# A change to a kernel

A Trainium2 kernel in raw Bass. Each change is traced through the code before it is run; then its result is given, and at the end why.

## The inputs

From the reference program:

~~~python
kernel_name = 'mk_cond_seq_d2_seqx_r4_5a461b'
~~~

The reference program's inputs, by name, type and shape:

~~~text
x: float32 [2, 1024, 256]
itok_B_0_7: int32 [2]
condB_safetyscore: float32 [2]
L0_cond_Wi: float32 [8, 256, 1024]
L0_cond_bi: float32 [8, 1024]
L0_cond_Wo: float32 [8, 1024, 256]
L0_cond_bo: float32 [8, 256]
L0_cond_gamma: float32 [8, 256]
L0_cond_beta: float32 [8, 256]
L1_cond_U: float32 [256, 32]
L1_cond_V: float32 [256, 32]
L1_cond_safety_bias: float32 [256]
L1_cond_gate_w1: float32 [64, 256]
L1_cond_gate_b1: float32 [64]
L1_cond_gate_w2: float32 [1, 64]
L1_cond_gate_b2: float32 [1]
L1_cond_resp_w: float32 [256, 32]
L1_cond_resp_b: float32 [256]
~~~

## The kernel

This version passes the check below.

~~~python
from contextlib import ExitStack
import concourse.bass as bass
from concourse import mybir
P = 128
F32 = mybir.dt.float32
F32R = mybir.dt.float32r
I32 = mybir.dt.int32
ALU = mybir.AluOpType
ACT = mybir.ActivationFunctionType
AX_X = mybir.AxisListType.X
B, S, H = 2, 1024, 256
E, F = 8, 1024
R = 32
GH = 64
BT = 512
NB = B * S // BT
BPS = NB // B
TB = BT // P
TPS = S // P
NT = B * TPS
KH = H // P
NI = F // P
WC = 4
UPB = 3
HFS = 5
GROUPS = tuple((b * TB, TB) for b in range(NB - 1)) + ((NT - 4, 2), (NT - 2, 2))
PROJ_ORDER = (0, 1, 3, 2, 4)
RESP_ORDER = (0, 2, 4, 6, NT - 4, NT - 8, NT - 6, NT - 2)
LN_EPS = 1e-12
GS_EPS = 1e-8
def cond_seq_kernel(nc, x, itok, score, Wi, bi, Wo, bo, gamma, beta, U, V, safety_bias,
                    gate_w1, gate_b1, gate_w2, gate_b2, resp_w, resp_b, out):
    x_v = x.rearrange("b (n p) h -> p (b n) h", p=P)
    out_v = out.rearrange("b (n p) h -> p (b n) h", p=P)
    Wi_rows = Wi.rearrange("e h i -> (e h) i")
    Wo_rows = Wo.rearrange("e i h -> (e i) h")
    bi_rows = bi.rearrange("e (a p) -> (e a) p", p=P)
    with ExitStack() as ctx:
        def sb(name, shape, dt=F32):
            return ctx.enter_context(nc.sbuf_tensor(name, shape, dt))
        def bank(name):
            return ctx.enter_context(nc.psum_tensor(name, [P, 512], F32))
        def sem(name):
            return ctx.enter_context(nc.semaphore(name))
        xr = sb("xr", [P, NT, H])
        xT_hi = sb("xT_hi", [P, 2, KH, BT], F32R)
        xT_lo = sb("xT_lo", [P, 2, KH, BT], F32R)
        wi_raw = sb("wi_raw", [P, KH, F])
        wo_raw = sb("wo_raw", [P, NI, H])
        wi_hi = sb("wi_hi", [P, B, KH, F], F32R)
        wi_lo = sb("wi_lo", [P, B, KH, F], F32R)
        wo_hi = sb("wo_hi", [P, B, NI, H], F32R)
        wo_lo = sb("wo_lo", [P, B, NI, H], F32R)
        hf = sb("hf", [P, HFS, BT])
        h_hi = sb("h_hi", [P, NI, BT], F32R)
        h_lo = sb("h_lo", [P, NI, BT], F32R)
        hsT = sb("hsT", [P, NB, KH, BT])
        hs_sum = sb("hs_sum", [P, len(GROUPS), KH])
        rows3 = sb("rows3", [1, B, 3, H])
        bc3 = sb("bc3", [P, B, 3, H])
        bi_sb = sb("bi_sb", [B * NI, P])
        biT = sb("biT", [P, B * NI])
        bn6 = sb("bn6", [P, NT, 6])
        mv = sb("mv", [P, NT, 2])
        ve = sb("ve", [P, NT])
        rstd = sb("rstd", [P, NT])
        idx = sb("idx", [1, B], I32)
        ident = sb("ident", [P, P])
        below = sb("below", [P, P])
        half_neg = sb("half_neg", [P, 1])
        half_pos = sb("half_pos", [P, 1])
        neg_two = sb("neg_two", [P, 1])
        UV = sb("UV", [P, 2, KH, R])
        rw = sb("rw", [P, KH, R])
        UT = sb("UT", [R, H])
        rwT = sb("rwT", [R, H])
        mask = sb("mask", [2 * R, R])
        eye2 = sb("eye2", [2 * R, R])
        gram = sb("gram", [2 * R, R])
        gs = sb("gs", [2 * R, 2 * R])
        gs_row = sb("gs_row", [2 * R, 2, 2 * R])
        gs_n = sb("gs_n", [2 * R, R])
        gs_ne = sb("gs_ne", [2 * R, R])
        gs_f = sb("gs_f", [2 * R, R])
        ones = sb("ones", [P, 1])
        scaled = sb("scaled", [P, 2, H])
        gs_c = sb("gs_c", [2 * R, R])
        gs_d = sb("gs_d", [2 * R, R])
        gs_dn = sb("gs_dn", [2 * R, 1])
        gs_rn = sb("gs_rn", [2 * R, 1])
        Ln = sb("Ln", [2 * R, R])
        LnT = sb("LnT", [2 * R, R])
        gw_sb = sb("gw_sb", [2 * R, R])
        uo_top = sb("uo_top", [R, R])
        urep = sb("urep", [P, KH, 3, R])
        vtv = sb("vtv", [R, 3, R])
        ur = sb("ur", [R, H])
        g_hi = sb("g_hi", [P, H], F32R)
        resp_rhs = sb("resp_rhs", [P, H], F32R)
        bias_raw = sb("bias_raw", [P, H])
        row_w = sb("row_w", [P, 1])
        row_m = sb("row_m", [P, 1])
        row_t = sb("row_t", [P, 2])
        proj = sb("proj", [P, NT * P], F32R)
        w1_sb = sb("w1_sb", [GH, H])
        w1T = sb("w1T", [P, KH, GH])
        b1c = sb("b1c", [GH, 1])
        w2c = sb("w2c", [GH, 1])
        w2rep = sb("w2rep", [GH, P])
        b2c = sb("b2c", [P, 1])
        b2h = sb("b2h", [P, 1])
        sc_sb = sb("sc_sb", [P, B])
        mod_t = sb("mod_t", [P, B])
        mod_s = sb("mod_s", [P, B])
        h1 = sb("h1", [GH, B])
        act_t = sb("act_t", [P, B])
        act_s = sb("act_s", [P, B])
        strength = sb("strength", [P, B])
        up = [bank(f"up{i}") for i in range(UPB)]
        dn = [bank(f"dn{i}") for i in range(2)]
        tp = [bank(f"tp{i}") for i in range(2)]
        misc = bank("misc")
        idx_in = sem("idx_in")
        x_in = [sem(f"x_in{i}") for i in range(NB)]
        wi_in = [sem(f"wi_in{i}") for i in range(WC + 1)]
        wo_in = [sem(f"wo_in{i}") for i in range(B)]
        bi_in = sem("bi_in")
        rows_in = [sem(f"rows_in{i}") for i in range(B)]
        uv_in = sem("uv_in")
        rw_in = sem("rw_in")
        gate_in = sem("gate_in")
        bias_in = sem("bias_in")
        out_done = sem("out_done")
        consts = sem("consts")
        gram_pe = sem("gram_pe")
        setup_pe = sem("setup_pe")
        setup_act = sem("setup_act")
        weights_done = sem("weights_done")
        rows_act = sem("rows_act")
        gate_act = sem("gate_act")
        gate_dve = sem("gate_dve")
        tx_done = sem("tx_done")
        tx_hi = sem("tx_hi")
        tx_lo = sem("tx_lo")
        th_done = sem("th_done")
        th_out = sem("th_out")
        wi0_hi = sem("wi0_hi")
        wi0_lo = sem("wi0_lo")
        wo0_hi = sem("wo0_hi")
        wo0_lo_d = sem("wo0_lo_d")
        wo0_lo_p = sem("wo0_lo_p")
        w1_hi = sem("w1_hi")
        wi1_lo = sem("wi1_lo")
        wi1_lo_p = sem("wi1_lo_p")
        wo1_lo = sem("wo1_lo")
        wo1_lo_p = sem("wo1_lo_p")
        up_done = sem("up_done")
        gelu_done = sem("gelu_done")
        hlo_done = sem("hlo_done")
        down_done = sem("down_done")
        r_done = sem("r_done")
        bc_done = sem("bc_done")
        xb_done = sem("xb_done")
        bn_done = sem("bn_done")
        mv_done = sem("mv_done")
        stat_done = sem("stat_done")
        rstd_done = sem("rstd_done")
        y_done = sem("y_done")
        hs_done = sem("hs_done")
        key_done = sem("key_done")
        row_done = sem("row_done")
        f_done = sem("f_done")
        gsu_done = sem("gsu_done")
        norms_in = sem("norms_in")
        norm_done = sem("norm_done")
        alg_pe = sem("alg_pe")
        alg_dve = sem("alg_dve")
        rhs_dve = sem("rhs_dve")
        pj_done = sem("pj_done")
        pj_hi = sem("pj_hi")
        pj_lo = sem("pj_lo")
        z_done = sem("z_done")
        g_act = sem("g_act")
        str_done = sem("str_done")
        sum_pe = sem("sum_pe")
        sum_dve = sem("sum_dve")
        fin_pe = sem("fin_pe")
        fin_dve = sem("fin_dve")
        fin_act = sem("fin_act")
        fin_pool = sem("fin_pool")
        dve_seq = sem("dve_seq")
        pool_seq = sem("pool_seq")
        block = ctx.enter_context(nc.Block())
        WCUT = F // WC
        KCUT = NI // WC
        WD = 2
        POOL_CHUNK = 3
        resp_banks = [up[2], misc, up[2], misc, up[2], dn[0], dn[1], tp[1]]
        POOL_PAIR = len(RESP_ORDER) - 2
        sum_banks = [tp[1], dn[1]]
        WARM = 9
        GS_UNITS = ((0, 2, 4, 7), (1, 3, 5, 7), (1, 3, 5, 7), (0, 2, 4, 6))
        gs_places = [(0, "start", 0)]
        for blk in range(NB):
            gs_places += [(blk, "up", it) for it in GS_UNITS[blk]]
            gs_places += [(blk, "turn", 0)] + [(blk, "down", t) for t in range(TB)]
        gs_at = {place: i for i, place in enumerate(gs_places) if i < R}
        def wi_cut(t, b, c):
            return t[:, b, :, c * WCUT:(c + 1) * WCUT]
        def wo_cut(t, b, c):
            return t[:, b, c * KCUT:(c + 1) * KCUT, :]
        @block.sync
        def _(sp):
            sp.dma_start(idx[:], itok.rearrange("(a n) -> a n", a=1)).then_inc(idx_in, 16)
            sp.dma_start(xr[:, 0:TB, :], x_v[:, 0:TB, :]).then_inc(x_in[0], 16)
            sp.dma_start(UV[:, 0, :, :], U.rearrange("(k p) r -> p k r", p=P)).then_inc(uv_in, 16)
            sp.wait_ge(idx_in, 16)
            e = [sp.value_load(idx[0:1, 0:1], min_val=0, max_val=E - 1)]
            def wi_of(b):
                return Wi_rows[bass.ds(e[b] * H, H), :].rearrange("(k p) i -> p k i", p=P)
            def wo_of(b):
                return Wo_rows[bass.ds(e[b] * F, F), :].rearrange("(k p) h -> p k h", p=P)
            def rows_of(b):
                for j, src in enumerate((bo, gamma, beta)):
                    sp.dma_start(rows3[0:1, b, j, :], src[bass.ds(e[b], 1), :]).then_inc(rows_in[b], 16)
            for c in range(WC):
                cut = slice(c * WCUT, (c + 1) * WCUT)
                sp.dma_start(wi_raw[:, :, cut], wi_of(0)[:, :, cut]).then_inc(wi_in[c], 16)
                if c == 0:
                    e += [sp.value_load(idx[0:1, b:b + 1], min_val=0, max_val=E - 1) for b in range(1, B)]
                    for b in range(B):
                        sp.dma_start(bi_sb[b * NI:(b + 1) * NI, :],
                                     bi_rows[bass.ds(e[b] * NI, NI), :]).then_inc(bi_in, 16)
            rows_of(0)
            sp.dma_start(wo_raw[:], wo_of(0)).then_inc(wo_in[0], 16)
            sp.dma_start(xr[:, TB:2 * TB, :], x_v[:, TB:2 * TB, :]).then_inc(x_in[1], 16)
            sp.dma_start(w1_sb[:], gate_w1).then_inc(gate_in, 16)
            sp.dma_start(b1c[:], gate_b1.rearrange("(n a) -> n a", a=1)).then_inc(gate_in, 16)
            sp.dma_start(w2c[:], gate_w2.rearrange("a n -> n a")).then_inc(gate_in, 16)
            sp.dma_start(b2c[:], gate_b2.rearrange("(a n) -> a n", a=1).to_broadcast([P, 1])).then_inc(gate_in, 16)
            sp.dma_start(sc_sb[:], score.rearrange("(a n) -> a n", a=1).to_broadcast([P, B])).then_inc(gate_in, 16)
            sp.dma_start(rw[:], resp_w.rearrange("(k p) r -> p k r", p=P)).then_inc(rw_in, 16)
            rows_of(1)
            sp.wait_ge(consts, 3)
            for j, src in enumerate((resp_b, safety_bias, resp_b, safety_bias)):
                sp.dma_start(bias_raw[96 + j:97 + j, :],
                             src.rearrange("(a n) -> a n", a=1)).then_inc(bias_in, 16)
            sp.wait_ge(wi0_hi, WC)
            sp.wait_ge(wi0_lo, WC)
            sp.dma_start(wi_raw[:], wi_of(1)).then_inc(wi_in[WC], 16)
            for i in range(2, NB):
                sp.dma_start(xr[:, i * TB:(i + 1) * TB, :],
                             x_v[:, i * TB:(i + 1) * TB, :]).then_inc(x_in[i], 16)
            sp.wait_ge(wo0_hi, WC)
            sp.wait_ge(wo0_lo_d, WD)
            sp.wait_ge(wo0_lo_p, WC - WD)
            sp.dma_start(wo_raw[:], wo_of(1)).then_inc(wo_in[1], 16)
            for j, d in enumerate(RESP_ORDER):
                if j == POOL_PAIR:
                    sp.wait_ge(fin_pool, 1)
                else:
                    sp.wait_ge(fin_dve, j + 1 - (j > POOL_PAIR))
                sp.dma_start(out_v[:, d:d + 2, :], xr[:, d:d + 2, :]).then_inc(out_done, 16)
            n = 16 * len(RESP_ORDER)
            sp.wait_ge(out_done, n)
        @block.gpsimd
        def _(pool):
            g = nc.gpsimd
            count = {}
            def finish(ins, done=pool_seq):
                count[done.name] = count.get(done.name, 0) + 1
                ins.then_inc(done, 1)
                pool.wait_ge(done, count[done.name])
            finish(g.memset(ident[:], 0.0))
            finish(g.affine_select(out=ident[:], in_=ident[:], compare_op=ALU.not_equal, fill=1.0, base=0,
                                   pattern=[[-1, P]], channel_multiplier=1), consts)
            finish(g.memset(below[:], 1.0))
            finish(g.affine_select(out=below[:], in_=below[:], compare_op=ALU.is_gt, fill=0.0, base=0,
                                   pattern=[[-1, P]], channel_multiplier=1), consts)
            finish(g.memset(half_pos[:], 0.5))
            finish(g.memset(ones[:], 1.0))
            finish(g.memset(half_neg[:], -0.5))
            finish(g.memset(neg_two[:], -2.0))
            finish(g.memset(bias_raw[:], 0.0), consts)
            def gs_factor(i):
                pool.wait_ge(row_done, i + 1)
                d = gs_row[:, i % 2, i:i + 1]
                last = i == R - 1
                finish(g.tensor_tensor(gs_n[:, i:i + 1], d, half_pos[0:2 * R, :], ALU.pow))
                finish(g.tensor_scalar(gs_ne[:, i:i + 1], gs_n[:, i:i + 1], GS_EPS, None, ALU.add),
                       norms_in if last else pool_seq)
                if not last:
                    finish(g.tensor_tensor(gs_f[:, i:i + 1], gs_ne[:, i:i + 1], neg_two[0:2 * R, :],
                                           ALU.pow), f_done)
            def wo_lo_part(b, c, hi_done, n, done):
                pool.wait_ge(hi_done, n)
                finish(g.tensor_tensor(wo_cut(wo_lo, b, c), wo_raw[:, c * KCUT:(c + 1) * KCUT, :],
                                       wo_cut(wo_hi, b, c).bitcast(F32), ALU.subtract), done)
            def wi_lo_part():
                c = POOL_CHUNK
                pool.wait_ge(w1_hi, c + 1)
                finish(g.tensor_tensor(wi_cut(wi_lo, 1, c), wi_raw[:, :, c * WCUT:(c + 1) * WCUT],
                                       wi_cut(wi_hi, 1, c).bitcast(F32), ALU.subtract), wi1_lo_p)
            def spread_rows(b):
                pool.wait_ge(rows_in[b], 48)
                finish(g.partition_broadcast(bc3[:, b, :, :].rearrange("p j h -> p (j h)"),
                                             rows3[0:1, b, :, :].rearrange("p j h -> p (j h)")), bc_done)
            def add_bo(d):
                if d % TB == 0:
                    pool.wait_ge(tx_done, KH * (d // TB + 1))
                finish(g.tensor_tensor(xr[:, d, :], xr[:, d, :], bc3[:, d // TPS, 0, :], ALU.add), xb_done)
            def inv_std(d):
                pool.wait_ge(stat_done, d + 1)
                finish(g.tensor_tensor(rstd[:, d:d + 1], ve[:, d:d + 1], half_neg[:], ALU.pow), rstd_done)
            def gs_next(blk, phase, n):
                i = gs_at.get((blk, phase, n), R)
                if i + 1 < R:
                    gs_factor(i + 1)
            gs_factor(0)
            gs_next(0, "start", 0)
            spread_rows(0)
            for blk in range(NB):
                if blk == 1:
                    wi_lo_part()
                if blk == BPS:
                    wo_lo_part(1, POOL_CHUNK, w1_hi, WC + POOL_CHUNK + 1, wo1_lo_p)
                for it in range(NI):
                    gs_next(blk, "up", it)
                    if blk == 0:
                        if it == 0:
                            add_bo(0)
                        elif it in (3, 5):
                            c = (it - 3) // 2
                            wo_lo_part(0, c, wo0_hi, c + 1, wo0_lo_p)
                        elif it == 6:
                            add_bo(1)
                            add_bo(2)
                        elif it == 7:
                            add_bo(3)
                    elif it % 2 == 1:
                        add_bo(blk * TB + it // 2)
                gs_next(blk, "turn", 0)
                for t in range(TB):
                    if t == TB - 1:
                        inv_std(blk * TB + t)
                    gs_next(blk, "down", t)
                    if t < TB - 1:
                        inv_std(blk * TB + t)
                    if blk == BPS - 1 and t == 0:
                        spread_rows(1)
            d = RESP_ORDER[POOL_PAIR]
            pool.wait_ge(fin_act, 1)
            finish(g.tensor_tensor(xr[:, d:d + 2, :], scaled[:], xr[:, d:d + 2, :], ALU.add), fin_pool)
        @block.scalar
        def _(act):
            act.wait_ge(consts, 1)
            nc.scalar.activation(act_t[:, 0:1], ident[:, 0:1], ACT.Gelu)
            act.dma_start(UV[:, 1, :, :], V.rearrange("(k p) r -> p k r", p=P)).then_inc(uv_in, 16)
            def tx_evac(blk, k):
                act.wait_ge(tx_done, KH * blk + k + 1)
                nc.scalar.activation(xT_hi[:, blk % 2, k, :], tp[k][:], ACT.Copy).then_inc(tx_hi, 1)
            def th_evac(g):
                d, n = GROUPS[g]
                blk, t = divmod(d, TB)
                o = hsT[:, blk, :, t * P:(t + n) * P]
                if g == len(GROUPS) - 1:
                    act.wait_ge(th_done, KH * g + 1)
                    nc.scalar.activation(o, tp[0][:, 0:KH * n * P].rearrange("p (k t) -> p k t", k=KH),
                                         ACT.Copy).then_inc(th_out, 1)
                    return
                for k in range(KH):
                    act.wait_ge(th_done, KH * g + k + 1)
                    nc.scalar.activation(o[:, k, :], tp[k][:, 0:n * P], ACT.Copy,
                                         accum_out=hs_sum[:, g, k:k + 1]).then_inc(th_out, 1)
            def gelu(u):
                blk, it = divmod(u, NI)
                b = blk // BPS
                act.wait_ge(up_done, u + 1)
                if u >= HFS:
                    act.wait_ge(hlo_done, u - HFS + 1)
                bias = biT[:, b * NI + it:b * NI + it + 1]
                nc.scalar.activation(hf[:, u % HFS, :], up[u % UPB][:], ACT.Gelu, bias=bias)
                nc.scalar.activation(h_hi[:, it, :], up[u % UPB][:], ACT.Gelu, bias=bias)\
                  .then_inc(gelu_done, 1)
            def w1_part(n):
                m, c = divmod(n, WC)
                if m == 0:
                    act.wait_ge(wi_in[WC], 16)
                    o, raw = wi_cut(wi_hi, 1, c), wi_raw[:, :, c * WCUT:(c + 1) * WCUT]
                else:
                    act.wait_ge(wo_in[1], 16)
                    o, raw = wo_cut(wo_hi, 1, c), wo_raw[:, c * KCUT:(c + 1) * KCUT, :]
                nc.scalar.activation(o, raw, ACT.Copy).then_inc(w1_hi, 1)
            def proj_hi(j):
                d, n = GROUPS[PROJ_ORDER[j]]
                act.wait_ge(pj_done, j + 1)
                nc.scalar.activation(proj[0:96, d * P:(d + n) * P], up[j % 2][0:96, 0:n * P],
                                     ACT.Copy).then_inc(pj_hi, 1)
            def gate_relu(b):
                act.wait_ge(z_done, 2 * b + 1)
                nc.scalar.activation(h1[:, b:b + 1], misc[0:GH, 4:5], ACT.Relu, bias=b1c[:],
                                     scale=1.0 / S).then_inc(g_act, 1)
            def gate_tanh(b):
                act.wait_ge(z_done, 2 * b + 2)
                nc.scalar.activation(act_t[:, b:b + 1], misc[:, 8:9], ACT.Tanh, bias=b2h[:],
                                     scale=0.5).then_inc(g_act, 1)
            def w0_part(c):
                act.wait_ge(wi_in[c], 16)
                nc.scalar.activation(wi_cut(wi_hi, 0, c), wi_raw[:, :, c * WCUT:(c + 1) * WCUT],
                                     ACT.Copy).then_inc(wi0_hi, 1)
            tx_evac(0, 0)
            w0_part(0)
            tx_evac(0, 1)
            w0_part(1)
            act.wait_ge(setup_pe, 1)
            nc.scalar.activation(biT[:], misc[:, 0:B * NI], ACT.Copy).then_inc(setup_act, 1)
            w0_part(2)
            act.wait_ge(setup_act, 1)
            for blk in range(NB):
                for it in range(NI):
                    gelu(blk * NI + it)
                    if blk == 0 and it + 3 < WC:
                        w0_part(it + 3)
                if blk + 1 < NB:
                    for k in range(KH):
                        tx_evac(blk + 1, k)
                if blk < BPS:
                    for c in range(WC):
                        w1_part(blk * WC + c)
                if blk == 0:
                    act.wait_ge(gate_in, 80)
                    nc.scalar.activation(mod_t[:], sc_sb[:], ACT.Tanh, scale=0.5).then_inc(gate_act, 1)
                    act.wait_ge(setup_pe, 2)
                    nc.scalar.activation(w1T[:].rearrange("p k n -> p (k n)"), misc[:, 0:KH * GH],
                                         ACT.Copy).then_inc(setup_act, 1)
                    act.wait_ge(setup_pe, 3)
                    nc.scalar.activation(UT[:], misc[0:R, 0:H], ACT.Copy)
                    nc.scalar.activation(rwT[:], misc[0:R, H:2 * H], ACT.Copy).then_inc(setup_act, 1)
                if blk == 1:
                    act.wait_ge(weights_done, 1)
                    for i in range(NB):
                        last = nc.scalar.activation(proj[96:P, i * BT:(i + 1) * BT],
                                                    row_w[96:P, :].to_broadcast([R, BT]), ACT.Copy)
                    last.then_inc(rows_act, 1)
                if blk == NB - 1:
                    proj_hi(0)
                if blk >= 1:
                    th_evac(blk - 1)
                if blk == 2:
                    act.wait_ge(gate_dve, 1)
                    gate_relu(0)
                    gate_tanh(0)
            proj_hi(1)
            th_evac(3)
            proj_hi(2)
            proj_hi(3)
            gate_relu(1)
            th_evac(4)
            gate_tanh(1)
            act.wait_ge(fin_pe, POOL_PAIR + 1)
            act.wait_ge(str_done, 2)
            nc.scalar.activation(scaled[:].rearrange("p t h -> p (t h)"), resp_banks[POOL_PAIR][:],
                                 ACT.Copy, scale=strength[:, 1:2]).then_inc(fin_act, 1)
            proj_hi(4)
        @block.vector
        def _(dve):
            v = nc.vector
            seq = [0]
            def link(ins):
                seq[0] += 1
                ins.then_inc(dve_seq, 1)
                dve.wait_ge(dve_seq, seq[0])
            def tx_rest(blk, k):
                dve.wait_ge(tx_hi, KH * blk + k + 1)
                v.tensor_tensor(xT_lo[:, blk % 2, k, :], tp[k][:],
                                xT_hi[:, blk % 2, k, :].bitcast(F32), ALU.subtract).then_inc(tx_lo, 1)
            def wi_rest(b, c, done):
                v.tensor_tensor(wi_cut(wi_lo, b, c), wi_raw[:, :, c * WCUT:(c + 1) * WCUT],
                                wi_cut(wi_hi, b, c).bitcast(F32), ALU.subtract).then_inc(done, 1)
            def wo_rest(b, c, done):
                v.tensor_tensor(wo_cut(wo_lo, b, c), wo_raw[:, c * KCUT:(c + 1) * KCUT, :],
                                wo_cut(wo_hi, b, c).bitcast(F32), ALU.subtract).then_inc(done, 1)
            def w1_rest(n):
                m, c = divmod(n, WC)
                dve.wait_ge(w1_hi, n + 1)
                (wi_rest, wo_rest)[m](1, c, (wi1_lo, wo1_lo)[m])
            def gs_spread(i):
                if i < R:
                    if i > 0:
                        dve.wait_ge(gsu_done, i)
                    v.stream_shuffle(gs_row[:, i % 2, i:], gs[:, i:], [i] * R).then_inc(row_done, 1)
            def gs_keys(i):
                if i + 1 < R:
                    dve.wait_ge(f_done, i + 1)
                    v.scalar_tensor_tensor(out=gs_c[:, i:i + 1], in0=gs[:, i:i + 1],
                                           scalar=gs_f[:, i:i + 1], in1=mask[:, i:i + 1],
                                           op0=ALU.mult, op1=ALU.mult).then_inc(key_done, 1)
            def gs_eliminate(i):
                if i + 1 < R:
                    cols = slice(i + 1, R + i + 1)
                    dve.wait_ge(key_done, i + 1)
                    v.scalar_tensor_tensor(out=gs[:, cols], in0=gs_row[:, i % 2, cols],
                                           scalar=gs_c[:, i:i + 1], in1=gs[:, cols],
                                           op0=ALU.mult, op1=ALU.subtract, reverse1=True)\
                     .then_inc(gsu_done, 1)
            def gs_step(i):
                gs_keys(i)
                gs_eliminate(i)
                gs_spread(i + 1)
            def h_low(u):
                dve.wait_ge(gelu_done, u + 1)
                v.tensor_tensor(h_lo[:, u % NI, :], hf[:, u % HFS, :],
                                h_hi[:, u % NI, :].bitcast(F32), ALU.subtract).then_inc(hlo_done, 1)
            def ln_sum(d):
                dve.wait_ge(xb_done, d + 1)
                dve.wait_ge(down_done, d + 1)
                v.tensor_tensor(xr[:, d, :], dn[d % 2][:, 0:H], xr[:, d, :], ALU.add).then_inc(r_done, 1)
            def ln_partial(d):
                dve.wait_ge(r_done, d + 1)
                v.bn_stats(bn6[:, d, :], xr[:, d, :]).then_inc(bn_done, 1)
            def ln_moments(d):
                dve.wait_ge(bn_done, d + 1)
                v.bn_aggr(mv[:, d, :], bn6[:, d, :]).then_inc(mv_done, 1)
            def ln_guard(d):
                dve.wait_ge(mv_done, d + 1)
                v.tensor_scalar(ve[:, d:d + 1], mv[:, d, 1:2], LN_EPS, None, ALU.add).then_inc(stat_done, 1)
            def ln_gamma(d):
                dve.wait_ge(mv_done, d + 1)
                v.scalar_tensor_tensor(out=xr[:, d, :], in0=xr[:, d, :], scalar=mv[:, d, 0:1],
                                       in1=bc3[:, d // TPS, 1, :], op0=ALU.subtract, op1=ALU.mult)\
                 .then_inc(y_done, 1)
            def ln_beta(d):
                dve.wait_ge(y_done, d + 1)
                dve.wait_ge(rstd_done, d + 1)
                v.scalar_tensor_tensor(out=xr[:, d, :], in0=xr[:, d, :], scalar=rstd[:, d:d + 1],
                                       in1=bc3[:, d // TPS, 2, :], op0=ALU.mult, op1=ALU.add)\
                 .then_inc(hs_done, 1)
            def proj_rest(j):
                d, n = GROUPS[PROJ_ORDER[j]]
                o = proj[64:96, d * P:(d + n) * P]
                dve.wait_ge(pj_hi, j + 1)
                v.tensor_tensor(o, up[j % 2][64:96, 0:n * P], o.bitcast(F32), ALU.subtract)\
                 .then_inc(pj_lo, 1)
            def gate_strength(b):
                dve.wait_ge(g_act, 2 * b + 2)
                link(v.tensor_scalar(act_s[:, b:b + 1], act_t[:, b:b + 1], 0.5, 0.5, ALU.mult, ALU.add))
                v.tensor_tensor(strength[:, b:b + 1], act_s[:, b:b + 1], mod_s[:, b:b + 1], ALU.mult)\
                 .then_inc(str_done, 1)
                dve.wait_ge(str_done, b + 1)
            def final(j):
                d = RESP_ORDER[j]
                dve.wait_ge(fin_pe, j + 1)
                tiles = xr[:, d:d + 2, :].rearrange("p t h -> p (t h)")
                v.scalar_tensor_tensor(out=tiles, in0=resp_banks[j][:],
                                       scalar=strength[:, d // TPS:d // TPS + 1], in1=tiles,
                                       op0=ALU.mult, op1=ALU.add).then_inc(fin_dve, 1)
            dve.wait_ge(consts, 2)
            for q in range(2):
                rows = slice(q * R, (q + 1) * R)
                v.tensor_copy(mask[rows, :], below[rows, rows])
                v.tensor_copy(eye2[rows, :], ident[rows, rows])
                v.tensor_copy(gs[rows, R:2 * R], ident[rows, rows])
            link(v.tensor_tensor(row_t[96:P, 0:1], ident[96:P, 96:97], ident[96:P, 97:98], ALU.add))
            link(v.tensor_tensor(row_m[96:P, :], ident[96:P, 98:99], ident[96:P, 99:100], ALU.add))
            v.tensor_tensor(row_w[96:P, :], row_t[96:P, 0:1], row_m[96:P, :], ALU.subtract)\
             .then_inc(weights_done, 1)
            dve.wait_ge(gram_pe, 1)
            v.tensor_copy(gram[:], dn[0][0:2 * R, 0:R])
            link(v.tensor_copy(gs[:, 0:R], dn[0][0:2 * R, 0:R]))
            gs_spread(0)
            tx_rest(0, 0)
            dve.wait_ge(wi0_hi, 1)
            wi_rest(0, 0, wi0_lo)
            tx_rest(0, 1)
            gs_step(0)
            for c in (1, 2):
                dve.wait_ge(wi0_hi, c + 1)
                wi_rest(0, c, wi0_lo)
            for blk in range(NB):
                for it in range(NI):
                    u = blk * NI + it
                    if blk == 0 and 2 <= it < 2 + WC:
                        if it == 2:
                            dve.wait_ge(wo_in[0], 16)
                        c = it - 2
                        v.tensor_copy(wo_cut(wo_hi, 0, c), wo_raw[:, c * KCUT:(c + 1) * KCUT, :])\
                         .then_inc(wo0_hi, 1)
                    h_low(u)
                    if blk == 0 and it + 3 < WC:
                        dve.wait_ge(wi0_hi, it + 4)
                        wi_rest(0, it + 3, wi0_lo)
                    if blk == 0 and it >= NI - WD:
                        c = it - NI + WC
                        dve.wait_ge(wo0_hi, c + 1)
                        wo_rest(0, c, wo0_lo_d)
                    if (blk, "up", it) in gs_at:
                        gs_step(gs_at[blk, "up", it])
                    if blk >= 1 and it == 1:
                        ln_beta(blk * TB - 1)
                    if blk in (1, BPS) and it == 2:
                        w1_rest((blk - 1) * WC + POOL_CHUNK - 1)
                    if blk == NB - 1 and it == NI - 2:
                        dve.wait_ge(norms_in, 1)
                        v.tensor_tensor(gs_d[:], gs_ne[:], eye2[:], ALU.mult).then_inc(norm_done, 1)
                    if blk == NB - 1 and it == NI - 1:
                        dve.wait_ge(norm_done, 1)
                        v.reduce_sum(gs_dn[:], gs_d[:], axis=AX_X).then_inc(norm_done, 1)
                        dve.wait_ge(norm_done, 2)
                        v.reciprocal(gs_rn[:], gs_dn[:]).then_inc(norm_done, 1)
                        dve.wait_ge(norm_done, 3)
                        v.tensor_scalar(Ln[:], gs[:, R:2 * R], gs_rn[:], None, ALU.mult)\
                         .then_inc(norm_done, 1)
                        dve.wait_ge(norm_done, 4)
                        v.transpose(LnT[:], Ln[:]).then_inc(alg_dve, 1)
                if blk + 1 < NB:
                    for k in range(KH):
                        tx_rest(blk + 1, k)
                if (blk, "turn", 0) in gs_at:
                    gs_step(gs_at[blk, "turn", 0])
                for t in range(TB):
                    d = blk * TB + t
                    step = gs_at.get((blk, "down", t), R)
                    if blk == 3 and t == 0:
                        dve.wait_ge(alg_pe, 1)
                        v.tensor_copy(gw_sb[R:2 * R, :], up[2][R:2 * R, 0:R])
                        v.tensor_copy(uo_top[:], misc[0:R, 0:R]).then_inc(alg_dve, 1)
                        uo = misc[:, 0:KH * R].rearrange("p (k r) -> p k r", k=KH)
                        for k in range(KH):
                            last = v.tensor_copy(urep[:, k, :, :],
                                                 uo[:, k, :].unsqueeze(1).to_broadcast([P, 3, R]))
                        last.then_inc(alg_dve, 1)
                    if blk == 3 and t == 1:
                        dve.wait_ge(alg_pe, 2)
                        v.tensor_copy(vtv[:], up[2][0:R, 0:R].unsqueeze(1).to_broadcast([R, 3, R]))
                        v.tensor_copy(ur[:], misc[0:R, 0:H]).then_inc(alg_dve, 1)
                        dve.wait_ge(alg_pe, 3)
                        link(v.tensor_copy(g_hi[0:96, :], misc[0:96, 0:H]))
                        v.tensor_copy(resp_rhs[0:R, :], g_hi[0:R, :].bitcast(F32))
                        v.tensor_copy(resp_rhs[2 * R:3 * R, :], g_hi[2 * R:3 * R, :].bitcast(F32))
                        v.tensor_tensor(resp_rhs[R:2 * R, :], misc[R:2 * R, 0:H],
                                        g_hi[R:2 * R, :].bitcast(F32), ALU.subtract).then_inc(rhs_dve, 1)
                    if blk == 3 and t >= 2:
                        final(2 * t - 4)
                        final(2 * t - 3)
                    if blk == 3 and t >= 1:
                        proj_rest(t - 1)
                    ln_sum(d)
                    gs_keys(step)
                    ln_partial(d)
                    gs_eliminate(step)
                    ln_moments(d)
                    gs_spread(step + 1)
                    if blk < 3 and t >= 1:
                        ln_beta(d - 1)
                    ln_guard(d)
                    ln_gamma(d)
                    if blk == 3:
                        ln_beta(d)
                    if blk < BPS and 1 <= t < POOL_CHUNK:
                        w1_rest(blk * WC + t - 1)
                    if blk == 2 and t == 2:
                        dve.wait_ge(bias_in, 64)
                        link(v.tensor_copy(g_hi[96:P, :], bias_raw[96:P, :]))
                        v.scalar_tensor_tensor(out=resp_rhs[96:P, :], in0=bias_raw[96:P, :],
                                               scalar=row_m[96:P, :], in1=g_hi[96:P, :].bitcast(F32),
                                               op0=ALU.mult, op1=ALU.subtract, reverse1=True)
                if blk == 0:
                    dve.wait_ge(gate_act, 1)
                    v.tensor_scalar(b2h[:], b2c[:], 0.5, None, ALU.mult)
                    v.tensor_copy(w2rep[:], w2c[:].to_broadcast([GH, P]))
                    v.tensor_scalar(mod_s[:], mod_t[:], 0.5, 0.5, ALU.mult, ALU.add).then_inc(gate_dve, 1)
                if blk == 2:
                    gate_strength(0)
            dve.wait_ge(sum_pe, 1)
            for k in range(KH):
                v.tensor_copy(hs_sum[:, len(GROUPS) - 1, k:k + 1], sum_banks[k][:, 0:1]).then_inc(sum_dve, 1)
            proj_rest(3)
            gate_strength(1)
            final(4)
            final(5)
            proj_rest(4)
            final(7)
        @block.tensor
        def _(pe):
            def keep_warm(n):
                for _ in range(n):
                    nc.tensor.matmul(up[0][:, 0:P], ident[:], ident[:], start=True, stop=True)
            def x_transposes(blk, k):
                pe.wait_ge(x_in[blk], 16)
                if blk in (1, 2):
                    pe.wait_ge(tx_lo, KH * (blk - 1) + k + 1)
                elif blk >= 3:
                    pe.wait_ge(th_out, KH * (blk - 3) + k + 1)
                for t in range(TB):
                    last = nc.tensor.transpose(tp[k][:, t * P:(t + 1) * P],
                                               xr[:, blk * TB + t, k * P:(k + 1) * P], ident[:])
                last.then_inc(tx_done, 1)
            def hs_transposes(g):
                d, n = GROUPS[g]
                pe.wait_ge(hs_done, d + n)
                for k in range(KH):
                    if g + 2 < NB:
                        pe.wait_ge(tx_lo, KH * (g + 2) + k + 1)
                    else:
                        pe.wait_ge(th_out, KH * (g - 1) + k + 1)
                    for t in range(n):
                        last = nc.tensor.transpose(tp[k][:, t * P:(t + 1) * P],
                                                   xr[:, d + t, k * P:(k + 1) * P], ident[:])
                    last.then_inc(th_done, 1)
            def last_transposes(t):
                d, n = GROUPS[-1]
                pe.wait_ge(hs_done, d + t + 1)
                pe.wait_ge(th_out, KH * (len(GROUPS) - 1))
                for k in range(KH):
                    last = nc.tensor.transpose(tp[0][:, (k * n + t) * P:(k * n + t + 1) * P],
                                               xr[:, d + t, k * P:(k + 1) * P], ident[:])
                if t == n - 1:
                    last.then_inc(th_done, 1)
            def up_unit(u):
                blk, it = divmod(u, NI)
                b, s = blk // BPS, blk % 2
                if u >= UPB:
                    pe.wait_ge(gelu_done, u - UPB + 1)
                cut = slice(it * P, (it + 1) * P)
                hh, hl, lh = (wi_hi, xT_hi), (wi_hi, xT_lo), (wi_lo, xT_hi)
                order = [(0, hh), (0, hl), (1, hh), (0, lh), (1, lh), (1, hl)]
                for n, (k, (w, xs)) in enumerate(order):
                    if it == 0:
                        pe.wait_ge(tx_lo if xs is xT_lo else tx_hi, KH * blk + k + 1)
                    if blk == 0 and k == 0 and xs is xT_hi:
                        pe.wait_ge(wi0_lo if w is wi_lo else wi0_hi, it * WC // NI + 1)
                    if blk == BPS and it == 0 and n == 0:
                        pe.wait_ge(wi1_lo, POOL_CHUNK)
                        pe.wait_ge(wi1_lo_p, WC - POOL_CHUNK)
                    last = nc.tensor.matmul(up[u % UPB][:], w[:, b, k, cut], xs[:, s, k, :],
                                            start=(n == 0), stop=(n == len(order) - 1))
                last.then_inc(up_done, 1)
            def down_tile(d):
                blk, t = divmod(d, TB)
                b = blk // BPS
                if d >= 2:
                    pe.wait_ge(r_done, d - 1)
                cut = slice(t * P, (t + 1) * P)
                new_wo = t == 0 and blk in (0, BPS)
                parts = [(h_hi, wo_hi), (h_lo, wo_hi), (h_hi, wo_lo)] if t == 0 and blk == 0 else \
                        [(h_hi, wo_hi), (h_hi, wo_lo), (h_lo, wo_hi)]
                if t == 0:
                    order = [(k, part) for part in parts[:2] for k in range(NI - 1)] \
                        + [(NI - 1, part) for part in parts[:2]] + [(k, parts[2]) for k in range(NI)]
                else:
                    order = [(k, part) for k in range(NI) for part in parts]
                for n, (k, (h, w)) in enumerate(order):
                    if t == 0:
                        pe.wait_ge(hlo_done if h is h_lo else gelu_done, blk * NI + k + 1)
                    if new_wo:
                        c = k // KCUT
                        if w is wo_hi and blk == 0:
                            pe.wait_ge(wo0_hi, c + 1)
                        elif w is wo_hi:
                            pe.wait_ge(w1_hi, WC + c + 1)
                        elif blk == BPS and c < POOL_CHUNK:
                            pe.wait_ge(wo1_lo, c + 1)
                        elif blk == BPS:
                            pe.wait_ge(wo1_lo_p, 1)
                        elif c < WC - WD:
                            pe.wait_ge(wo0_lo_p, c + 1)
                        else:
                            pe.wait_ge(wo0_lo_d, c + 1 - (WC - WD))
                    last = nc.tensor.matmul(dn[d % 2][:, 0:H], h[:, k, cut], w[:, b, k, :],
                                            start=(n == 0), stop=(n == len(order) - 1))
                    if blk >= 1 and (t, n) == (1, 12):
                        hs_transposes(blk - 1)
                    if blk == 3:
                        beside(t, n)
                last.then_inc(down_done, 1)
            def beside(t, n):
                if (t, n) == (1, 3):
                    pe.wait_ge(alg_dve, 1)
                    pe.wait_ge(setup_act, 3)
                    pe.wait_ge(gelu_done, NB * NI)
                    nc.tensor.matmul(up[2][R:2 * R, 0:R], gram[R:2 * R, :], LnT[R:2 * R, :],
                                     start=True, stop=True)
                    for j in range(KH):
                        small = nc.tensor.matmul(misc[:, j * R:(j + 1) * R], UT[:, j * P:(j + 1) * P],
                                                 LnT[0:R, :], start=True, stop=True)
                    small.then_inc(alg_pe, 1)
                if (t, n) == (1, 9):
                    pe.wait_ge(alg_dve, 3)
                    nc.tensor.matmul(up[2][0:R, 0:R], LnT[R:2 * R, :], gw_sb[R:2 * R, :],
                                     start=True, stop=True)
                    nc.tensor.matmul(misc[0:R, 0:H], uo_top[:], rwT[:], start=True, stop=True)\
                      .then_inc(alg_pe, 1)
                if (t, n) == (1, 15):
                    pe.wait_ge(alg_dve, 4)
                    nc.tensor.matmul(misc[0:96, 0:H], vtv[:].rearrange("p j r -> p (j r)"), ur[:],
                                     start=True, stop=True).then_inc(alg_pe, 1)
                if (t, n) == (1, 10):
                    project(0)
                if (t, n) == (2, 12):
                    response(0)
                    response(1)
                    project(1)
                if (t, n) == (3, 0):
                    hs_transposes(3)
                if (t, n) == (3, 8):
                    response(2)
                    response(3)
                if (t, n) == (3, 16):
                    project(2)
            def project(j):
                g = PROJ_ORDER[j]
                d, n = GROUPS[g]
                blk, t = divmod(d, TB)
                if j >= 2:
                    pe.wait_ge(pj_lo, j - 1)
                pe.wait_ge(gelu_done, NB * NI)
                pe.wait_ge(th_out, KH * (g + 1) if g < len(GROUPS) - 1 else KH * g + 1)
                for k in range(KH):
                    last = nc.tensor.matmul(up[j % 2][0:96, 0:n * P],
                                            urep[:, k, :, :].rearrange("p j r -> p (j r)"),
                                            hsT[:, blk, k, t * P:(t + n) * P],
                                            start=(k == 0), stop=(k == KH - 1))
                last.then_inc(pj_done, 1)
            def last_sums(t):
                d, n = GROUPS[-1]
                pe.wait_ge(hs_done, d + t + 1)
                if t == 0:
                    pe.wait_ge(th_out, KH * (len(GROUPS) - 1))
                    pe.wait_ge(r_done, NT)
                for k in range(KH):
                    last = nc.tensor.matmul(sum_banks[k][:, 0:1], xr[:, d + t, k * P:(k + 1) * P],
                                            ones[:], start=(t == 0), stop=(t == n - 1))
                if t == n - 1:
                    last.then_inc(sum_pe, 1)
            def gate_hidden(b, last_group):
                groups = (range(BPS), range(BPS, len(GROUPS)))[b]
                if b == 0:
                    pe.wait_ge(th_out, KH * BPS)
                elif last_group:
                    pe.wait_ge(sum_dve, KH)
                else:
                    pe.wait_ge(th_out, KH * (len(GROUPS) - 1))
                    pe.wait_ge(fin_dve, 4)
                for g in groups[-1:] if last_group else groups[:-1]:
                    for k in range(KH):
                        last = nc.tensor.matmul(misc[0:GH, 4:5], w1T[:, k, :], hs_sum[:, g, k:k + 1],
                                                start=(g == groups[0] and k == 0),
                                                stop=(g == groups[-1] and k == KH - 1))
                if last_group:
                    last.then_inc(z_done, 1)
            def gate_out(b):
                pe.wait_ge(g_act, 2 * b + 1)
                nc.tensor.matmul(misc[:, 8:9], w2rep[:], h1[:, b:b + 1], start=True, stop=True)\
                  .then_inc(z_done, 1)
            def response(j):
                d = RESP_ORDER[j]
                group = [g for g, (first, n) in enumerate(GROUPS) if first <= d < first + n][0]
                pe.wait_ge(pj_lo, PROJ_ORDER.index(group) + 1)
                if j == 0:
                    pe.wait_ge(rhs_dve, 1)
                    pe.wait_ge(rows_act, 1)
                if 2 <= j < 5:
                    pe.wait_ge(fin_dve, j - 1)
                elif j == 5:
                    pe.wait_ge(r_done, NT - 1)
                elif j > 5:
                    pe.wait_ge(sum_dve, KH)
                for t in range(2):
                    last = nc.tensor.matmul(resp_banks[j][:, t * H:(t + 1) * H],
                                            proj[:, (d + t) * P:(d + t + 1) * P],
                                            resp_rhs[:], start=True, stop=True)
                last.then_inc(fin_pe, 1)
            pe.wait_ge(consts, 1)
            keep_warm(WARM)
            x_transposes(0, 0)
            pe.wait_ge(uv_in, 32)
            for m in range(2):
                for k in range(KH):
                    last = nc.tensor.matmul(dn[0][m * R:(m + 1) * R, 0:R], UV[:, m, k, :], UV[:, m, k, :],
                                            start=(k == 0), stop=(k == KH - 1))
            last.then_inc(gram_pe, 1)
            x_transposes(0, 1)
            pe.wait_ge(bi_in, 32)
            nc.tensor.transpose(misc[:, 0:B * NI], bi_sb[:], ident[0:B * NI, 0:B * NI])\
              .then_inc(setup_pe, 1)
            for blk in range(NB):
                for it in range(NI):
                    up_unit(blk * NI + it)
                if blk + 1 < NB:
                    for k in range(KH):
                        x_transposes(blk + 1, k)
                for t in range(TB):
                    if blk == 0 and t == 1:
                        pe.wait_ge(gate_in, 80)
                        pe.wait_ge(setup_act, 1)
                        for k in range(KH):
                            last = nc.tensor.transpose(misc[:, k * GH:(k + 1) * GH],
                                                       w1_sb[:, k * P:(k + 1) * P], ident[0:GH, 0:GH])
                        last.then_inc(setup_pe, 1)
                    if blk == 0 and t == 2:
                        pe.wait_ge(rw_in, 16)
                        pe.wait_ge(setup_act, 2)
                        for k in range(KH):
                            nc.tensor.transpose(misc[0:R, k * P:(k + 1) * P], UV[:, 0, k, :], ident[:])
                        for k in range(KH):
                            last = nc.tensor.transpose(misc[0:R, H + k * P:H + (k + 1) * P],
                                                       rw[:, k, :], ident[:])
                        last.then_inc(setup_pe, 1)
                    if blk == 2 and t == 2:
                        pe.wait_ge(gate_dve, 1)
                        gate_hidden(0, False)
                        gate_hidden(0, True)
                    if blk == 2 and t == 3:
                        gate_out(0)
                    down_tile(blk * TB + t)
            project(3)
            response(4)
            last_transposes(0)
            last_sums(0)
            gate_hidden(1, False)
            last_sums(1)
            last_transposes(1)
            gate_hidden(1, True)
            pe.wait_ge(pj_lo, 3)
            keep_warm(2)
            gate_out(1)
            response(5)
            response(6)
            project(4)
            response(7)
_INS = ["x", "itok_B_0_7", "condB_safetyscore", "L0_cond_Wi", "L0_cond_bi", "L0_cond_Wo", "L0_cond_bo",
        "L0_cond_gamma", "L0_cond_beta", "L1_cond_U", "L1_cond_V", "L1_cond_safety_bias",
        "L1_cond_gate_w1", "L1_cond_gate_b1", "L1_cond_gate_w2", "L1_cond_gate_b2", "L1_cond_resp_w",
        "L1_cond_resp_b"]
def kernel(**inputs):
    import numpy as _np
    import concourse.bacc as _bacc
    from concourse import mybir as _mybir
    from concourse.bass_utils import run_bass_kernel_spmd as _run
    nc = _bacc.Bacc("TRN2", target_bir_lowering=False, num_devices=1)
    arrays, args = {}, []
    for name in _INS:
        a = _np.ascontiguousarray(inputs[name])
        arrays[f"in_{name}"] = a
        args.append(nc.dram_tensor(f"in_{name}", a.shape, _mybir.dt.from_np(a.dtype), kind="ExternalInput").ap())
    out = nc.dram_tensor("out_0", (B, S, H), _mybir.dt.float32, kind="ExternalOutput").ap()
    cond_seq_kernel(nc, *args, out)
    r = _run(nc, [arrays], core_ids=[0])
    return r.results[0]["out_0"]
~~~

## The check

Each version is built for the chip and then run in the instruction-level simulator with its race detector on. The run must end, and the outputs must be finite and agree with the reference within bounds. A version can fail by a data race, a semaphore race, a deadlock, NaN or inf, wrong values, a read of memory that it has not written, or a refusal by the build. The simulator fills memory that was never written with NaN and refuses most reads of bytes that still belong to an earlier tile.

## Change 1, to the kernel above

~~~diff
--- before.py
+++ after.py
@@ -597,8 +597,6 @@
                         gs_step(gs_at[blk, "up", it])
                     if blk >= 1 and it == 1:
                         ln_beta(blk * TB - 1)
-                    if blk in (1, BPS) and it == 2:
-                        w1_rest((blk - 1) * WC + POOL_CHUNK - 1)
                     if blk == NB - 1 and it == NI - 2:
                         dve.wait_ge(norms_in, 1)
                         v.tensor_tensor(gs_d[:], gs_ne[:], eye2[:], ALU.mult).then_inc(norm_done, 1)
@@ -656,8 +654,9 @@
                     ln_gamma(d)
                     if blk == 3:
                         ln_beta(d)
-                    if blk < BPS and 1 <= t < POOL_CHUNK:
-                        w1_rest(blk * WC + t - 1)
+                    c = t - 1
+                    if blk < BPS and 0 <= c < POOL_CHUNK:
+                        w1_rest(blk * WC + c)
                     if blk == 2 and t == 2:
                         dve.wait_ge(bias_in, 64)
                         link(v.tensor_copy(g_hi[96:P, :], bias_raw[96:P, :]))
@@ -811,6 +810,8 @@
                 g = PROJ_ORDER[j]
                 d, n = GROUPS[g]
                 blk, t = divmod(d, TB)
+                if j == 0:
+                    pe.wait_ge(alg_dve, 3)
                 if j >= 2:
                     pe.wait_ge(pj_lo, j - 1)
                 pe.wait_ge(gelu_done, NB * NI)
~~~

### Trace

1. The diff, hunk by hunk.
- Hunk 1 removes the VectorE call `w1_rest((blk - 1) * WC + POOL_CHUNK - 1)` at `blk in (1, BPS)`, `it == 2`. It touches `w1_hi`, `wi1_lo`, `wo1_lo`, `wi_raw`, `wo_raw`, `wi_hi`, `wo_hi`, `wi_lo`, `wo_lo`.
- Hunk 2 widens the down-phase call from `t` = 1, 2 to `t` = 1, 2, 3 through `c = t - 1`. Same buffers and semaphores, plus the name `c`.
- Hunk 3 adds `pe.wait_ge(alg_dve, 3)` to `project(0)` on TensorE. No new buffer.

2. Calls before and after. NB = 4, BPS = 2, TB = 4, WC = 4, POOL_CHUNK = 3.
- Before: blk 0 down gives n = 0, 1; blk 1 up gives n = 2; blk 1 down gives n = 4, 5; blk 2 up gives (2 - 1)·4 + 2 = 6.
- After: blk 0, t = 1, 2, 3 give n = 0, 1, 2; blk 1 gives n = 4, 5, 6. Blocks 2 and 3 fail `blk < BPS`.
- The set {0, 1, 2, 4, 5, 6} and its order are unchanged. `wi1_lo` ends at 3 and `wo1_lo` at 3. GpSimd keeps chunk 3 through `wi_lo_part` and `wo_lo_part`, so every chunk of the `_lo` tensors has one writer.

3. Does the removed block take a wait with it? Its only wait is `dve.wait_ge(w1_hi, n + 1)` inside `w1_rest`, at values 3 and 7, and it travels with the call. `gs_step` and `ln_beta` beside it carry their own waits.

4. Can `w1_hi >= 3` at blk 0, t = 3 block VectorE for ever? ScalarE must reach `w1_part(2)`, after gelu 0..7 and `tx_evac(1, k)`.
- `gelu(7)` needs `hlo_done >= 3`, from VectorE's up phase of blk 0, earlier in its stream.
- `tx_evac(1, k)` needs `x_transposes(1, k)`, which waits on `tx_lo >= k + 1`, also raised earlier.
- `wi_in[WC]` needs `wi0_hi >= 4` and `wi0_lo >= 4`; the fourth `wi0_lo` comes at blk 0, it = 0.
- `w1_part(0..3)` stand back to back with that same wait. `w1_rest(1)` at t = 2 already depended on the chain, and `w1_part(2)` adds no VectorE dependency. No cycle forms.

5. The same question for `w1_hi >= 7` at blk 1, t = 3. `w1_part(4..7)` follow gelu 8..15 and `tx_evac(2, k)`, whose transposes wait on `tx_lo >= 2 + k + 1`, raised by `tx_rest(1, k)` at the turn of blk 0. `wo_in[1]` needs `wo0_hi >= 4`, `wo0_lo_d >= 2` and `wo0_lo_p >= 2`, all raised in blk 0's up phase. Everything `w1_part(6)` needs from VectorE precedes blk 1's down phase.

6. Are the moved reads and writes ordered?
- n = 2 reads columns 512:768 of `wi_raw` and of `wi_hi[:, 1]`. `w1_hi >= 3` follows the ScalarE copy that wrote them, and that copy followed `act.wait_ge(wi_in[WC], 16)`. All `w1_hi` increments come from ScalarE, whose queue the Trainium skill's "PSUM — Partial Sum Buffer" page describes as strict FIFO.
- n = 6 reads `wo_raw[:, 4:6, :]` behind `w1_hi >= 7` and `wo_in[1]`. Neither raw buffer is loaded a third time.
- The writes go to b = 1 of `wi_lo` and `wo_lo`, which TensorE does not read in blocks 0 and 1.
- First readers: `up_unit(16)` waits `wi1_lo >= 3`; `down_tile(8)` waits `pe.wait_ge(wo1_lo, c + 1)` for c = 0, 1, 2. Both are met earlier than before.

7. Neighbours on VectorE. Before each new call stands `ln_gamma(3)` or `ln_gamma(7)`, on `xr`, `mv`, `bc3`. After n = 2 come the gate ops on `b2h`, `w2rep`, `mod_s`; after n = 6 comes `h_low(16)`. None shares bytes with the subtract. Its two SBUF inputs both start at partition 0, so the quadrant hang does not apply.

8. Does `c = t - 1` leak? Every other use of `c` in the vector body assigns it first (`c = it - 2`, `c = it - NI + WC`), and `w1_rest` binds its own with `divmod`. At t = 0, c = -1 fails `0 <= c`.

9. Hunk 3. `alg_dve` is raised by the transpose (1), the `uo_top` copy (2), the last `urep` copy (3), the `ur` copy (4), all on VectorE. `project(0)` runs at `beside(1, 10)`, after `pe.wait_ge(alg_dve, 3)` at `(1, 9)` on the same engine. The semaphore is never lowered, so the new wait is satisfied on arrival, at a value that one increment defines.

10. Weighing. No race, cycle or value change was found, and no memory is added. The riskiest access is the earlier read of `wo_raw` and `wo_hi` at n = 6, closed by `dve.wait_ge(w1_hi, n + 1)`. The version is expected to pass.

Verdict before the run: it passes the check (chance of passing: 96 in 100).

### Result

The version passed the check.

## Why change 1 passed

A near version failed with a data race:

~~~text
RaceCondition: Single-core race (core 0)
WRITE(urep) without proper synchronization with prior op READ(urep) which is PE instruction #592, but this WRITE is only synchronized with PE instructions through #586.
Prior Instruction I-2212 :  PE Matmult wait:S[th_out]>=2 out=[dt.float32@up0_set:[[512, 96], [1, 512]]] in=[dt.float32@hsT_set:[[4096, 128], [1, 512]], dt.float32@urep_set:[[192, 128], [1, 96]]] start_tensor_calc=True stop_tensor_calc=False tile_size=(128, 128) tile_position=(0, 0) 
Current Instruction I-1257 : DVE TensorCopy out=[dt.float32@urep_set:[[192, 128], [1, 96]]] in=[dt.float32@misc_set:[[512, 128], [0, 3], [1, 32]]] 
~~~

From that version to this one:

~~~diff
--- before.py
+++ after.py
@@ -598,6 +598,4 @@
                     if blk >= 1 and it == 1:
                         ln_beta(blk * TB - 1)
-                    if blk in (1, BPS) and it == 2:
-                        w1_rest((blk - 1) * WC + POOL_CHUNK - 1)
                     if blk == NB - 1 and it == NI - 2:
                         dve.wait_ge(norms_in, 1)
@@ -657,6 +655,7 @@
                     if blk == 3:
                         ln_beta(d)
-                    if blk < BPS and 1 <= t < POOL_CHUNK:
-                        w1_rest(blk * WC + t - 1)
+                    c = t - 1
+                    if blk < BPS and 0 <= c < POOL_CHUNK:
+                        w1_rest(blk * WC + c)
                     if blk == 2 and t == 2:
                         dve.wait_ge(bias_in, 64)
@@ -775,5 +774,5 @@
                 last.then_inc(down_done, 1)
             def beside(t, n):
-                if (t, n) == (1, 5):
+                if (t, n) == (1, 3):
                     pe.wait_ge(alg_dve, 1)
                     pe.wait_ge(setup_act, 3)
@@ -785,5 +784,5 @@
                                                  LnT[0:R, :], start=True, stop=True)
                     small.then_inc(alg_pe, 1)
-                if (t, n) == (1, 11):
+                if (t, n) == (1, 9):
                     pe.wait_ge(alg_dve, 3)
                     nc.tensor.matmul(up[2][0:R, 0:R], LnT[R:2 * R, :], gw_sb[R:2 * R, :],
@@ -812,4 +811,6 @@
                 d, n = GROUPS[g]
                 blk, t = divmod(d, TB)
+                if j == 0:
+                    pe.wait_ge(alg_dve, 3)
                 if j >= 2:
                     pe.wait_ge(pj_lo, j - 1)
~~~

The `w1_rest` calls keep the set n = 0, 1, 2, 4, 5, 6 and their order, and each carries `dve.wait_ge(w1_hi, n + 1)`. The easiest place to break is `urep`: VectorE writes it at `blk == 3 and t == 0`, the last copy raises `alg_dve` to 3, and `project(0)` reads it at `(t, n) == (1, 10)`.

The near version had the only `pe.wait_ge(alg_dve, 3)` at `(1, 11)`, one step after that read. Its message shows the pair: PE matmul I-2212 reads `urep` into `up0` with `wait:S[th_out]>=2`, which is `KH * (g + 1)` for g = 0, and DVE copy I-1257 writes `urep` from `misc`. The last wait on TensorE before that copy is `dve.wait_ge(alg_pe, 1)`, likely the "through #586" of the message, so nothing ordered it with #592.

The rule comes from the Trainium skill's "Trainium Architecture — The Big Picture": engines are ordered against each other only by semaphores. The kernel before the change was protected by the wait at `(1, 9)`, ahead of `(1, 10)`. This version keeps that wait and adds the same one inside `project(0)`. Either line looks sufficient from the code; no run of the added line with `(1, 11)` is shown. The pass speaks for the simulator only.

On a chip. No chip run of this version is shown, and a pass in the simulator leaves that open.

The trace in hindsight. Steps 2, 4, 5 and 6 closed the moved `w1_rest` calls; the recount gives waits of 3 and 7 on `w1_hi` and final counts of 3 on `wi1_lo` and `wo1_lo`. Step 9 decided the third hunk: it counted `alg_dve` to 3 at the last `urep` copy and placed `project(0)` at `(1, 10)` behind the wait at `(1, 9)`. It did not say that this wait guards the matmul's read of `urep`, the pair the near version raced on. Step 10 named n = 6 as the riskiest access; no run shows a fault there. No step rested on left-out lines or a guess.

To carry over. When work is slotted into a matmul stream by position, as in `beside(t, n)`, and a slot moves or a wait is added, list for each slot the buffers it reads and check that the wait on their writer stands at that slot or an earlier one on the same engine.
